# A change to a kernel

A Trainium2 kernel in raw Bass. Each change is traced through the code before it is run; then its result is given, and at the end why.

## The inputs

From the reference program:

~~~python
kernel_name = 'mk_xattn_seq_d1_seqx_r2_432b35'
~~~

The reference program's inputs, by name, type and shape:

~~~text
x: float32 [16, 256, 512]
ctx_1024: float32 [16, 256, 512]
fside_BxSx2_0: float32 [16, 256, 2]
fside_BxS2x2_0: float32 [16, 256, 2]
mask_BxS2_bf1: bool [16, 256]
L0_xattn_q_norm_g: float32 [512]
L0_xattn_q_norm_b: float32 [512]
L0_xattn_kv_norm_g: float32 [512]
L0_xattn_kv_norm_b: float32 [512]
L0_xattn_in_proj_w: float32 [1536, 512]
L0_xattn_in_proj_b: float32 [1536]
L0_xattn_out_proj_w: float32 [512, 512]
L0_xattn_out_proj_b: float32 [512]
L0_xattn_spatial_scale: float32 [16]
L0_xattn_spatial_offset: float32 [16]
L0_xattn_mlp_norm_g: float32 [512]
L0_xattn_mlp_norm_b: float32 [512]
L0_xattn_mlp_w1: float32 [2048, 512]
L0_xattn_mlp_b1: float32 [2048]
L0_xattn_mlp_w2: float32 [512, 2048]
L0_xattn_mlp_b2: float32 [512]
~~~

## The kernel

This version passes the check below. Parts that the changes do not touch are left out, as marked.

~~~python
import itertools
from contextlib import ExitStack
import concourse.bass as bass
from concourse import mybir
F32 = mybir.dt.float32
F16 = mybir.dt.float16
BF16 = mybir.dt.bfloat16
U8 = mybir.dt.uint8
ALU = mybir.AluOpType
ACT = mybir.ActivationFunctionType
AX = mybir.AxisListType
P = 128
# ... lines 13 to 21 left out
class Gate:
    def __init__(self, engine):
        self.engine, self.reached = engine, {}
    def wait_ge(self, sem, value):
        if value > self.reached.get(id(sem), 0):
            self.reached[id(sem)] = value
            self.engine.wait_ge(sem, value)
# ... lines 29 to 31 left out
def build_block(nc, x, ctx, tok_xy, q_xy, mask, w_qkv, w_o, w_1, w_2, cols, b_o, b_2, sp_scale, sp_offset, out, w2_dram):
    B, L, D = x.shape
    T = ctx.shape[1]
# ... lines 35 to 38 left out
    LC, TC = L // P, T // P
    HG, HPG = H // 4, 4
    MT = FF // P
# ... lines 42 to 45 left out
    assert (B, L, T, D, HD, KT, HG, MT) == (16, 256, 256, 512, 32, 4, 4, 16)
    es = ExitStack()
    with es:
        ARENA, ARENA_END = 16512, 229344
        at, top = {}, [ARENA]
        def sb(name, shape, dt, off=None):
            size = mybir.dt.size(dt)
            for n in shape[1:]:
                size *= n
            if off is None:
                off = top[0]
                top[0] += (size + 31) // 32 * 32
                assert top[0] <= ARENA_END, (name, top[0])
            at[name] = off
            return nc.alloc_sbuf_tensor_at(name, shape, dt, offset=off)
        SOFT_RING, NAT_RING, PT_RING, STACK_RING, DIST_RING, X1_RING, U_RING, HID_RING, W2_RING = 6, 4, 6, 2, 2, 6, 2, 2, 3
        CH, XT_RING, C_STAGES = 4, 3, 3
# ... lines 63 to 65 left out
        q_neg = sb("q_neg", [P, B * LC * 2], F32)
# ... lines 67 to 75 left out
        row_inv = sb("row_inv", [P, SOFT_RING, LC], F32)
        sums = sb("sums", [P, 17], F32)
        ssq = sb("ssq", [P, 16], F32)
        w_ssq = sb("w_ssq", [P, 2, KT], F32)
        mix = sb("mix", [P, 3], F32)
        bias_d = sb("bias_d", [P, 9], F32)
        norm2 = sb("norm2", [P, 13], F32)
        norm = sb("norm", [P, 13], F32)
        inv = sb("inv", [P, 13], F32)
        gain = sb("gain", [P, 3, KT], F32)
        gain_1 = sb("gain_1", [P, 4, KT], F32)
        b_scale = sb("b_scale", [P, 2], F32)
        factor = sb("factor", [P, 5], F32)
        up_scale = sb("up_scale", [P, 4], F32)
        w_2_scale = sb("w_2_scale", [P, 4], F32)
        hid_norm = sb("hid_norm", [P, 2, 4], F32)
        hid_scale = sb("hid_scale", [P, 4], F32)
        one = sb("one", [P, 1], F32)
        bias_qkv = sb("bias_qkv", [P, 3 * KT], F32)
        bias_1 = sb("bias_1", [P, MT], F32)
        b_o_sb = sb("b_o", [P, D], F32)
        b_2_sb = sb("b_2", [P, D], F32)
        w_sec = [sb(f"w_{n}", [P, 2, KT, D], F16) for n in "qkvo"]
        w_1_sb = sb("w_1", [P, 2, KT, FF], F16)
        w_2_sb = sb("w_2", [P, W2_RING, 2, D], F16)
        raw = sb("raw", [P, 4, D], F32)
        x1_n = sb("x1_n", [P, D], F32)
        x_nat = sb("x_nat", [P, 2, 2, D], F16)
        xT = sb("xT", [P, XT_RING, 2, 2 * KT, P], F16)
        qk_parts = sb("qk_parts", [P, 3, 3, L], F16)
        stack = sb("stack", [P, STACK_RING, HPG, 2, L], F16)
        soft = sb("soft", [P, SOFT_RING, LC, T], F32)
        p_nat = sb("p_nat", [P, NAT_RING, 2, LC, T], F16)
        pT = sb("pT", [P, PT_RING, 2 * LC * TC, P], F16)
        v_parts = sb("v_parts", [P, 2, TC, 2, D], F16)
        dist = sb("dist", [P, DIST_RING, LC, T], F32)
        attnT = sb("attnT", [P, 2, 2, HG, L], F16)
# ... lines 113 to 118 stand in the diff
        w_stage = [sb(f"w_stage{i}", [P, KT, D], F32, at["w_1"] + i * KT * D * 4) for i in range(4)]
        c_stage = [sb(f"c_stage{i}", [P, KT, D], F32, off) for i, off in enumerate((at["u"], at["hid"], at["hT"]))]
        square_out = sb("square_out", [P, KT * D], F32, at["x1"])
        half_out = sb("half_out", [P, 2, D], BF16, at["h_nat"] + 2 * D * 2)
        mask_f32 = sb("mask_f32", [B, T], F32, at["x1"] + (KT + 1) * D * 4 + 4 * T)
        sq = sb("sq", [P, LC, T], F32, at["x1_n"])
        row_kv = sb("row_kv", [1, D], F32, at["x1"] + KT * D * 4)
        row_q = sb("row_q", [1, D], F32, at["h_nat"] + 2 * D * 2)
        rows_1 = sb("rows_1", [P, D], F32, at["x1"] + (KT + 1) * D * 4)
        bias_v = sb("bias_v", [P, KT, P], F32, at["x1"] + KT * D * 4)
        mask_u8 = sb("mask_u8", [B, T], U8, at["x1"] + (KT + 1) * D * 4)
        cols_sq = sb("cols_sq", [P, cols.shape[1]], F32, at["x1"] + (KT + 1) * D * 4 + T)
        mask_row = sb("mask_row", [B, T], F16, at["x1"] + (KT + 1) * D * 4 + 2 * T)
        def bank(name):
            return es.enter_context(nc.psum_tensor(name, [P, 512], F32))
        ps_s = bank("ps_s")
        ps_pv = bank("ps_pv")
        ps_qk = bank("ps_qk")
        ps_vo = bank("ps_vo")
        ps_up = [bank("ps_up0"), bank("ps_up1")]
        ps_down = [bank("ps_down0"), bank("ps_down1")]
        def sem(name):
            return es.enter_context(nc.semaphore(name))
        def sems(name, count):
            return [sem(f"{name}{i}") for i in range(count)]
        DMA = 16
        G_Q, B_Q, G_KV, B_KV, B_IN, G_M, B_M, B_1 = 0, 4, 8, 12, 16, 28, 32, 36
        SEC_Q, SEC_K, SEC_V, SEC_O = range(4)
        ITEM, GROUP, BATCH = 1, HPG, H
        W1, W2 = range(2)
        N_CHUNKS = MT // CH
        ALL, FIRST = 20, 32
        def by_scalar(i):
            return i < FIRST and (i % 2 == 1 or i >= ALL)
        def n_scalar(i):
            return sum(by_scalar(k) for k in range(min(i + 1, FIRST)))
        def n_phi(i):
            return i + 1 - n_scalar(i)
        UP = 31
        DOWN = UP + 6
        N_STEPS = B * MT
        FIRST_SLOT, LAST_SLOT = -32, DOWN + N_STEPS + 4
        s_cols, s_small, s_bo, s_b2, s_mask, s_id = [sem(n) for n in ("s_cols", "s_small", "s_bo", "s_b2", "s_mask", "s_id")]
        s_raw, s_st, s_ag, s_ve, s_rs, s_ap = sems("s_raw", 4), sem("s_st"), sem("s_ag"), sem("s_ve"), sem("s_rs"), sem("s_ap")
        s_xhi, s_xlo, s_xt = sem("s_xhi"), sem("s_xlo"), sems("s_xt", 4)
        s_qk, s_qkhi, s_qklo, s_stack = sem("s_qk"), sem("s_qkhi"), sem("s_qklo"), sems("s_stack", STACK_RING)
        s_v, s_vhi, s_vlo = sem("s_v"), sem("s_vhi"), sem("s_vlo")
        s_xy, s_sq, s_d2, s_dist, s_mrow = sem("s_xy"), sem("s_sq"), sem("s_d2"), sem("s_dist"), sem("s_mrow")
        s_bias, s_score, s_max, s_exp, s_one, s_inv, s_phi, s_plo = [
            sem(n) for n in ("s_bias", "s_score", "s_max", "s_exp", "s_one", "s_inv", "s_phi", "s_plo")]
        s_pnorm, s_phi_odd = sem("s_pnorm"), sem("s_phi_odd")
        s_pt, s_pv, s_ahi, s_alo = sems("s_pt", PT_RING), sem("s_pv"), sem("s_ahi"), sem("s_alo")
        s_res, s_xbo, s_o, s_x1, s_xb2 = sems("s_res", X1_RING), sem("s_xbo"), sem("s_o"), sem("s_x1"), sem("s_xb2")
        s_hst, s_hag, s_hve, s_hrs, s_hap = [sem(n) for n in ("s_hst", "s_hag", "s_hve", "s_hrs", "s_hap")]
        s_hhi, s_hlo, s_ht = sem("s_hhi"), sem("s_hlo"), sems("s_ht", 2)
        s_m1, s_u, s_gelu, s_hidhi, s_hidlo, s_m2, s_out = [
            sem(n) for n in ("s_m1", "s_u", "s_gelu", "s_hidhi", "s_hidlo", "s_m2", "s_out")]
        s_w2, s_store = sems("s_w2_", W2_RING), sems("s_store", X1_RING)
        s_w, s_wk, s_wq, s_wc = sems("s_w", 2), sems("s_wk", KT), sems("s_wq", KT), [sems(f"s_wc{i}_", 2) for i in range(C_STAGES)]
        s_colsq, s_colsum, s_wsq, s_tot, s_mix, s_n2, s_pow, s_gs, s_cst = [
            sem(n) for n in ("s_colsq", "s_colsum", "s_wsq", "s_tot", "s_mix", "s_n2", "s_pow", "s_gs", "s_cst")]
        s_whi, s_wlo, s_w2st, s_invw, s_wh = sem("s_whi"), sem("s_wlo"), sems("s_w2st", W2_RING), sem("s_invw"), sem("s_wh")
        s_mkept, s_tv, s_brow, s_bcol, s_brow_o, s_bo_all = sem("s_mkept"), sem("s_tv"), sem("s_brow"), sem("s_bcol"), sem("s_brow_o"), sem("s_bo_all")
        s_row, s_rowd, s_rowd_1 = sem("s_row"), sems("s_rowd", 3), sem("s_rowd_1")
        ID_ONES, ID_HALF, ID_FILL, ID_STACK = 1, 3, 4, 6
        AT = {SEC_K: 0, SEC_Q: 1, SEC_V: 2, SEC_O: 3}
        N_W, AT_W1, AT_W2 = 12, 4, 8
        WSQ = (KT, 2 * KT, 2 * KT + 1, 2 * KT + 2)
        BIAS_K, BIAS_Q, BIAS_V, BIAS_1 = 2, 4, 5, 6
        GS = list(itertools.accumulate((2, 4, 1, 2) + (1, 1, 1, 2) + (1, 1, 1, 1)))
        GS_ALL = GS[-1] + 2
        GAINED_Q = GS[0] + 2
        TOTAL = (-30, -28, -4, -2) + tuple(range(0, 32, 4))
        NORM = (-28, -25, -3, -1) + tuple(range(1, 33, 4))
        GAIN = (-27, -24, -3, 0) + tuple(range(2, 34, 4))
        ROW_K, ROW_Q, ROW_V, ROW_1 = 1, 2, 3, 4
        def n_piece(n, k):
            return 4 + KT * n + k + 1
        def n_hi(w, k):
            return KT * w + k + 1
        def n_tile(b, n):
            return 4 * b + n + 1
        def n_half(b, tt):
            return 2 * b + tt + 1
        def n_pair(b, which):
            return 2 * b + which + 1
        def n_qk(G, which):
            return 2 * G + which + 1
        def n_stack(G):
            return DMA * (HPG * (G // STACK_RING + 1) + G // HG + 1)
        def n_pt(i):
            return DMA * (i // PT_RING + 1)
        QK_PROJ = -7
        V_PROJ, O_PROJ, H_APPLY = (0, 4), (23, 25), (25, 27)
        vo_uses = []
        for slot in range(FIRST_SLOT, LAST_SLOT):
            for tt in range(2):
                vo_uses += [("v", b, tt) for b in due(slot, V_PROJ[tt], BATCH, B)]
                vo_uses += [("o", b, tt) for b in due(slot, O_PROJ[tt], BATCH, B)]
        vo_before = dict(zip(vo_uses[1:], vo_uses))
        def vo_empty(use):
            if use not in vo_before:
                return s_vlo, 0
            kind, b, n = vo_before[use]
            return {"v": (s_vlo, n_half(b, n)), "o": (s_x1, n_half(b, n))}[kind]
        x_rows = x.rearrange("b (c p) d -> (b c) p d", p=P)
        c_rows = ctx.rearrange("b (c p) d -> (b c) p d", p=P)
        out_rows = out.rearrange("b (c p) d -> (b c) p d", p=P)
        ps_bias = {SEC_K: ps_down[0], SEC_Q: ps_down[1], SEC_V: ps_down[0]}
        ps_bias_1, ps_tot = ps_up[1], ps_up[0]
        MIX = {0: 0, 1: 1, 2: 0, 4: 2, 5: 2, 6: 2, 7: 2}
        def of_tensor(w):
            return slice(13 + w, 14 + w)
        fill = attnT[:, 0, HI, 0:2, :]
        mask_kept = stack[97:97 + B, 0, 0, 0, :]
        def pair(which):
            return slice(2 * which, 2 * which + 2)
        def at_tile(slot, steady, *early):
            for b, slots in enumerate(early):
                yield from ((b, n) for n in range(4) if slot == slots[n])
            for n in range(4):
                for b in due(slot, steady[n] + BATCH * len(early), BATCH, B - len(early)):
                    yield b + len(early), n
        def at_pair(slot, steady, *early):
            for b, slots in enumerate(early):
                yield from ((b, which) for which in range(2) if slot == slots[which])
# ... lines 245 to 255 stand in the diff
            return 1 - G % 2
        def qk_of(G, which):
            place = 1 if which else 2 * (G % 2)
            his = slice(1, 3) if which else slice(0, 2)
            return ps_qk[:, which * L:(which + 1) * L], qk_parts[:, his, place, :], qk_parts[:, 0 if which else 2, place, :]
        def qk_bias(G, which):
            sec = SEC_Q if which else SEC_K
            return bias_qkv[:, sec * KT + G % HG:sec * KT + G % HG + 1]
        def w_src(sec):
            src = w_o if sec == SEC_O else w_qkv[:, sec * D:(sec + 1) * D]
            return src.rearrange("(k p) n -> p k n", p=P)
        def c_half(n, half_of):
            if n < N_CHUNKS:
                rows = w_1[2 * half_of * P:(2 * half_of + 2) * P, n * D:(n + 1) * D]
            else:
                m = KT * (n - N_CHUNKS) + 2 * half_of
                rows = w_2[m * P:(m + 2) * P, :]
            return rows.rearrange("(k p) n -> p k n", p=P)
        def staged(n, k):
            return c_stage[n % C_STAGES][:, k, :]
        def n_staged(n):
            return DMA * (n // C_STAGES + 1)
        def w2_stage(s):
            return w_2_sb[:, s % W2_RING, :, :].bitcast(F32).rearrange("p w n -> p (w n)")
        def sync_program(engine):
            e, gate = engine, Gate(engine)
            def load_tile(b, n):
# ... lines 283 to 291 stand in the diff
                gate.wait_ge(s_score, 4 * (G - STACK_RING) + 4)
                gate.wait_ge(s_id, ID_STACK)
                for j in range(HPG):
                    src = qk_parts[32 * j:32 * j + 32, :, G % 2:G % 2 + 2, :].rearrange("p r w l -> p r (w l)")
                    dst = stack[0:96, ring, j, :, :].rearrange("p w l -> p (w l)")
                    e.dma_start(dst, src).then_inc(s_stack[ring], DMA)
                if G % HG < STACK_RING:
                    gate.wait_ge(s_mkept, DMA)
                    src = mask_kept[b:b + 1, :].rearrange("p (o t) -> p o t", o=1).to_broadcast([1, HPG, T])
# ... lines 301 to 306 stand in the diff
                e.dma_start_transpose(pT[:, i % PT_RING, :, :], src).then_inc(s_pt[i % PT_RING], DMA)
            def bias_turn(sec):
                gate.wait_ge(s_row, AT[sec] + 1)
                e.dma_start(bias_qkv[:, sec * KT:(sec + 1) * KT], (row_q if sec == SEC_Q else row_kv)[:]).then_inc(s_rowd[sec], DMA)
            def bias_turn_1():
                gate.wait_ge(s_row, ROW_1)
                for c in range(N_CHUNKS):
                    e.dma_start(bias_1[:, c * CH:(c + 1) * CH], rows_1[32 * c:32 * c + 1, :]).then_inc(s_rowd_1, DMA)
            def keep_mask():
                gate.wait_ge(s_mrow, 2)
                e.dma_start(mask_kept, mask_row[:]).then_inc(s_mkept, DMA)
            def x_turn(b, n):
                gate.wait_ge(s_xlo, n_tile(b, n))
                if n < 2:
                    gate.wait_ge(s_qk, n_qk(4 * (b - 2) + 3, 1))
                else:
                    gate.wait_ge(s_qk, n_qk(4 * (b - 1) + 3, 0))
                    gate.wait_ge(s_v, n_half(b - 1, 1))
                e.dma_start_transpose(xT_of(b, n // 2)[:, n % 2, :, :], x_nat[:, n % 2, :, :].rearrange("p w d -> p (w d)")).then_inc(s_xt[n], DMA)
            def h_turn(b, tt):
                gate.wait_ge(s_hlo, n_half(b, tt))
                gate.wait_ge(s_m1, MT * (b - 1))
                gate.wait_ge(s_wlo, n_piece(2 * N_CHUNKS - 3, KT - 1))
                e.dma_start_transpose(hT[:, b % 2, tt, :, :], h_nat[:, tt, :, :].rearrange("p w d -> p (w d)")).then_inc(s_ht[tt], DMA)
            def load_residual(t):
                ring = t % X1_RING
                gate.wait_ge(s_wsq, WSQ[3])
                gate.wait_ge(s_brow_o, 1)
                if t >= KT:
                    gate.wait_ge(s_rowd_1, N_CHUNKS * DMA)
                gate.wait_ge(s_store[ring], DMA * (t // X1_RING))
                e.dma_start(x1[:, ring, :], x_rows[t]).then_inc(s_res[ring], DMA)
            def load_w2(s):
                ring = s % W2_RING
                gate.wait_ge(s_w2st[ring], DMA * ((MT - 1 - ring) // W2_RING + 1))
                gate.wait_ge(s_m2, s - W2_RING + 1)
                e.dma_start(w2_stage(s), w2_dram[s % MT]).then_inc(s_w2[ring], DMA)
            def store_out(t):
                gate.wait_ge(s_out, t + 1)
                e.dma_start(out_rows[t], x1[:, t % X1_RING, :]).then_inc(s_store[t % X1_RING], DMA)
            def load_weight(sec):
                e.dma_start(w_stage[sec][:], w_src(sec)).then_inc(s_w[sec - SEC_V], DMA)
            def load_quarters(sec):
                for k in range(KT):
                    e.dma_start(w_stage[sec][:, k, :], w_src(sec)[:, k, :]).then_inc((s_wk if sec == SEC_K else s_wq)[k], DMA)
            def load_chunk(n, half_of):
                if n >= C_STAGES:
                    gate.wait_ge(s_wlo, n_piece(n - C_STAGES, 2 * half_of + 1))
                    gate.wait_ge(s_brow, 3 + min(n - C_STAGES + 1, N_CHUNKS))
                dst = c_stage[n % C_STAGES][:, 2 * half_of:2 * half_of + 2, :]
                e.dma_start(dst, c_half(n, half_of)).then_inc(s_wc[n % C_STAGES][half_of], DMA)
            def store_w2(s):
                gate.wait_ge(s_wlo, n_piece(N_CHUNKS, s))
                e.dma_start(w2_dram[s], w2_stage(s)).then_inc(s_w2st[s % W2_RING], DMA)
            def load_small():
                e.dma_start(scale_neg[:], sp_scale.to_broadcast([P, H])).then_inc(s_small, DMA)
                e.dma_start(offset_sb[:], sp_offset.to_broadcast([P, H])).then_inc(s_small, DMA)
                e.dma_start(q_neg[:], q_xy).then_inc(s_small, DMA)
            def load_mask():
                e.dma_start(mask_u8[:], mask).then_inc(s_mask, DMA)
            def load_out_bias():
                e.dma_start(b_o_sb[:], b_o.to_broadcast([P, D])).then_inc(s_bo, DMA)
            def load_mlp_bias():
                e.dma_start(b_2_sb[:], b_2.to_broadcast([P, D])).then_inc(s_b2, DMA)
            for slot in range(FIRST_SLOT, LAST_SLOT + 1):
                if slot == -32:
                    e.dma_start(cols_sb[:], cols).then_inc(s_cols, DMA)
                for sec, at_slot in ((SEC_K, -31), (SEC_Q, -29)):
                    if slot == at_slot:
                        load_quarters(sec)
                for sec, at_slot in ((SEC_V, -25), (SEC_O, -14)):
                    if slot == at_slot:
                        load_weight(sec)
                if slot == -28:
# ... lines 381 to 386 stand in the diff
                    load_mlp_bias()
                for sec, at_slot in ((SEC_K, -25), (SEC_Q, -24), (SEC_V, 1)):
                    if slot == at_slot:
                        bias_turn(sec)
                if slot == 18:
                    bias_turn_1()
                if slot == -4:
                    keep_mask()
                for G in due(slot, QK_PROJ + 4, GROUP, N_HG):
                    stack_copies(G)
                for i in due(slot, 4, ITEM, N_ITEMS):
                    p_turn(i)
                for b, n in at_tile(slot, (-18, -17, -9, -8), (-27, -26, -20, -19), (5, 6, 8, 9), (14, 15, 23, 24)):
                    x_turn(b, n)
                for tt in range(LC):
                    for b in due(slot, H_APPLY[tt] + 2, BATCH, B):
                        h_turn(b, tt)
                for s in due(slot, 20, ITEM, MT):
                    store_w2(s)
                for s in due(slot, DOWN - 2, ITEM, N_STEPS):
# ... lines 407 to 413 stand in the diff
                        load_residual(2 * b + tt)
                    for b in due(slot, DOWN + MT + 2 + tt, BATCH, B):
                        store_out(2 * b + tt)
                for step in due(slot, -6, 2 * ITEM, 2 * N_CHUNKS * 2):
                    load_chunk(*divmod(step, 2))
            for ring in range(X1_RING):
                last = (N_TILES - 1 - ring) // X1_RING
                e.wait_ge(s_store[ring], DMA * (last + 1))
        def tensor_program(engine):
            e, gate = engine, Gate(engine)
            def weight_bias(sec):
                gate.wait_ge(s_cols, DMA)
                b_ln = B_Q if sec == SEC_Q else B_KV
                if sec == SEC_V:
                    gate.wait_ge(s_row, ROW_K)
                for k in range(KT):
                    if sec == SEC_V:
                        gate.wait_ge(s_w[0], DMA)
                    else:
                        gate.wait_ge((s_wk if sec == SEC_K else s_wq)[k], DMA)
                    mm = e.matmul(ps_bias[sec][0:1, :], cols_sb[:, b_ln + k:b_ln + k + 1], w_stage[sec][:, k, :],
                                  start=(k == 0), stop=(k == KT - 1))
                mm.then_inc(s_brow)
            def w1_bias(c, k):
                gate.wait_ge(s_wc[c % C_STAGES][k // 2], n_staged(c))
                mm = e.matmul(ps_bias_1[32 * c:32 * c + 1, :], cols_sb[:, B_M + k:B_M + k + 1], staged(c, k),
                              start=(k == 0), stop=(k == KT - 1))
                if k == KT - 1:
                    mm.then_inc(s_brow)
            def value_bias_out():
                gate.wait_ge(s_bcol, BIAS_V)
                gate.wait_ge(s_w[1], DMA)
                for k in range(KT):
                    mm = e.matmul(ps_down[0][:], bias_v[:, k, :], w_stage[SEC_O][:, k, :], start=(k == 0), stop=(k == KT - 1))
                mm.then_inc(s_brow_o)
            def column_totals():
                gate.wait_ge(s_colsum, 1)
                gate.wait_ge(s_id, ID_ONES)
                e.matmul(ps_tot[:, 0:13], one[:].to_broadcast([P, P]), sums[:, 0:13], start=True, stop=True).then_inc(s_tot)
            def total(w):
                gate.wait_ge(s_mix, 4)
                gate.wait_ge(s_n2, w)
                factors = (mix[:, MIX[w]:MIX[w] + 1] if w in MIX else one[:]).to_broadcast([P, P])
# ... lines 457 to 469 left out
            def qk_project():
                for G in range(N_HG):
                    b, hg = divmod(G, HG)
                    for which, sec in ((0, SEC_K), (1, SEC_Q)):
# ... lines 474 to 477 left out
                        for k in range(KT):
                            for wp, xp in PASSES:
# ... lines 480 to 484 left out
                                yield
            def vo_project():
                for use in vo_uses:
# ... lines 488 to 495 left out
                    for k in range(KT):
                        for xp, wp in PASSES:
# ... lines 498 to 506 left out
                            yield
            def scores(i):
# ... lines 509 to 512 left out
                for lc in range(LC):
                    mm = e.matmul(ps_s[:, lc * T:(lc + 1) * T], stack[0:97, ring, j, query, lc * P:(lc + 1) * P],
                                  stack[0:97, ring, j, 1 - query, :], start=True, stop=True)
                mm.then_inc(s_score)
            def attend(G):
# ... lines 518 to 523 left out
                for n, (tc, pp, vp) in enumerate(rounds):
                    for j in range(HPG):
                        h = hg * HPG + j
                        mm = e.matmul(ps_pv[32 * j:32 * j + 32, 0:L], v_parts[:, b % 2, tc, vp, h * HD:(h + 1) * HD],
                                      pT[:, (4 * G + j) % PT_RING, pp * LC * TC + tc:(pp + 1) * LC * TC:TC, :],
                                      start=(n == 0), stop=(n == len(rounds) - 1))
                mm.then_inc(s_pv)
            def mlp_up(s):
                b, m = divmod(s, MT)
                for tt in range(LC):
                    gate.wait_ge(s_ht[tt], DMA * (b + 1))
# ... lines 535 to 617 left out
        def scalar_program(engine):
            e, gate = engine, Gate(engine)
            def columns_square():
                gate.wait_ge(s_cols, DMA)
                e.activation(cols_sq[:], cols_sb[:], ACT.Square).then_inc(s_colsq)
            def quarter_squares(sec):
                for k in range(KT):
                    gate.wait_ge((s_wk if sec == SEC_K else s_wq)[k], DMA)
                    gate.wait_ge(s_wsq, KT * AT[sec] - KT + k + 1)
                    e.activation(square_out[:, k * D:(k + 1) * D], w_stage[sec][:, k, :], ACT.Square,
                                 accum_out=w_ssq[:, AT[sec], k:k + 1]).then_inc(s_wsq)
            def weight_square(sec):
# ... lines 630 to 632 left out
                e.activation(square_out[:], w_stage[sec][:].rearrange("p k n -> p (k n)"), ACT.Square,
                             accum_out=sums[:, of_tensor(w)]).then_inc(s_wsq)
            def half_square(n, half_of):
# ... lines 636 to 638 left out
                e.activation(half_out[:], c_stage[n % C_STAGES][:, 2 * half_of:2 * half_of + 2, :], ACT.Square,
# ... lines 640 to 664 left out
                gate.wait_ge(s_gs, GS[AT_W2 + c])
                gate.wait_ge(s_w2st[s % W2_RING], DMA * (s // W2_RING))
                e.activation(w_2_sb[:, s % W2_RING, HI, :], staged(N_CHUNKS + c, m), ACT.Copy, scale=w_2_scale[:, c:c + 1]).then_inc(s_whi)
            def v_hi(b, tt):
                gate.wait_ge(s_v, n_half(b, tt))
                gate.wait_ge(s_pv, 4 * (b - 2) + 4)
                e.activation(v_parts[:, b % 2, tt, HI, :], ps_vo[:], ACT.Copy).then_inc(s_vhi)
            def qk_hi(G, which):
                gate.wait_ge(s_qk, n_qk(G, which))
                read_by = G - 1 if which else G - 2
                if read_by >= 0:
                    gate.wait_ge(s_stack[read_by % STACK_RING], n_stack(read_by))
                gate.wait_ge(s_bcol, BIAS_Q if which else BIAS_K)
                src, hi, _ = qk_of(G, which)
                twice = src.rearrange("p (o l) -> p o l", o=1).to_broadcast([P, 2, L])
                e.activation(hi, twice, ACT.Identity, bias=qk_bias(G, which)).then_inc(s_qkhi)
            def exps(i):
                ring = i % SOFT_RING
                gate.wait_ge(s_one, (i - SOFT_RING) // 2 + 1)
                for lc in range(LC):
                    gate.wait_ge(s_max, 2 * i + lc + 1)
                    e.activation(soft[:, ring, lc, :], soft[:, ring, lc, :], ACT.Exp, scale=-1.0, bias=neg_max[:, ring, lc:lc + 1],
                                 accum_out=row_sum[:, ring, lc:lc + 1]).then_inc(s_exp)
            def scaled_sums(k):
                pair_of = slice(2 * k % SOFT_RING, 2 * k % SOFT_RING + 2)
                gate.wait_ge(s_exp, 4 * k + 4)
                gate.wait_ge(s_inv, k - SOFT_RING // 2 + 1)
                e.activation(row_one[:, pair_of, :], row_sum[:, pair_of, :], ACT.Copy, scale=1.0 / P_SCALE).then_inc(s_one)
            def p_hi_odd(i):
                nat, ring = i % NAT_RING, i % SOFT_RING
                gate.wait_ge(s_pnorm, n_scalar(i))
                if i >= NAT_RING:
                    gate.wait_ge(s_pt[(i - NAT_RING) % PT_RING], n_pt(i - NAT_RING))
                e.activation(p_nat[:, nat, HI, :, :], soft[:, ring, :, :], ACT.Copy).then_inc(s_phi_odd)
            def attn_hi(G):
                b, hg = divmod(G, HG)
                gate.wait_ge(s_pv, G + 1)
                gate.wait_ge(s_o, n_half(b - 2, 1))
                e.activation(attnT[:, b % 2, HI, hg, :], ps_pv[:, 0:L], ACT.Copy, scale=1.0 / P_SCALE).then_inc(s_ahi)
            def dist_square(b, c):
                gate.wait_ge(s_xy, DMA * (b + 1))
                gate.wait_ge(s_cst, 1)
                gate.wait_ge(s_bias, H * (b - DIST_RING + 1))
                gate.wait_ge(s_d2, b)
                gate.wait_ge(s_hlo, 2 * (b - 2))
# ... lines 710 to 716 stand in the diff
                e.activation(d, d, ACT.Sqrt).then_inc(s_dist)
            def up_out(s):
                chunk, i = divmod(s, CH)
                gate.wait_ge(s_m1, s + 1)
                gate.wait_ge(s_hidlo, chunk - U_RING + 1)
                gate.wait_ge(s_gs, GS[AT_W1 + 3])
                gate.wait_ge(s_bcol, BIAS_1)
                gate.wait_ge(s_wlo, n_piece(2 * N_CHUNKS - 2, KT - 1))
                e.activation(u[:, chunk % U_RING, i, :], ps_up[s % 2][:, 0:L], ACT.Identity, scale=up_scale[:, chunk % N_CHUNKS:chunk % N_CHUNKS + 1],
                             bias=bias_1[:, s % MT:s % MT + 1]).then_inc(s_u)
            def mlp_gelu(chunk):
                gate.wait_ge(s_u, CH * (chunk + 1))
                tile = u[:, chunk % U_RING, :, :]
                e.activation(tile, tile, ACT.Gelu).then_inc(s_gelu)
            for slot in range(FIRST_SLOT, LAST_SLOT + 1):
                if slot == -32:
                    columns_square()
                for k in due(slot, 2, 2, N_ITEMS // 2):
                    scaled_sums(k)
                for which in range(2):
                    for G in due(slot, QK_PROJ + 2 * which + 1, GROUP, N_HG):
                        qk_hi(G, which)
                for G in due(slot, 10, GROUP, N_HG):
                    if slot >= UP:
                        attn_hi(G)
                for i in due(slot, 3, ITEM, N_ITEMS):
                    if by_scalar(i):
                        p_hi_odd(i)
                for i in due(slot, 0, ITEM, N_ITEMS):
                    exps(i)
                for G in due(slot, 10, GROUP, N_HG):
                    if slot < UP:
                        attn_hi(G)
                for s in due(slot, UP, ITEM, N_STEPS):
                    up_out(s)
                for tt in range(TC):
                    for b in due(slot, V_PROJ[tt] + 2, BATCH, B):
                        v_hi(b, tt)
                for sec, at_slot in ((SEC_K, -26), (SEC_Q, -24), (SEC_V, 0)):
                    if slot == at_slot:
                        bias_row(sec)
                if slot == 17:
                    bias_rows_1()
                for sec, at_slot in ((SEC_K, -25), (SEC_Q, -20), (SEC_V, -3)):
                    if slot == at_slot:
                        weight_hi(sec, range(KT))
                for half_of in due(slot, 1, ITEM, 2):
                    weight_hi(SEC_O, range(2 * half_of, 2 * half_of + 2))
                for sec, at_slot in ((SEC_K, -31), (SEC_Q, -30)):
                    if slot == at_slot:
# ... lines 767 to 779 stand in the diff
                for step in due(slot, 2, ITEM, MT):
                    w1_hi(*divmod(step, KT))
                for s in due(slot, 18, ITEM, MT):
# ... lines 783 to 789 stand in the diff
            def column_sums():
                gate.wait_ge(s_colsq, 1)
                e.tensor_reduce(sums[:, 0:13], cols_sq[:].rearrange("p (s k) -> p s k", k=KT), AX.X, ALU.add).then_inc(s_colsum)
            def mix_columns():
                gate.wait_ge(s_tot, 1)
                for n, (g, shift) in enumerate(((2, 3), (0, 1), (7, 8))):
                    e.scalar_tensor_tensor(out=mix[:, n:n + 1], in0=ps_tot[:, shift:shift + 1], scalar=1.0 / D, in1=sums[:, g:g + 1],
                                           op0=ALU.mult, op1=ALU.add).then_inc(s_mix)
                e.tensor_scalar(bias_d[:], ps_tot[:, 4:13], 1.0 / D, None, ALU.mult).then_inc(s_mix)
            def square_norm(w):
                gate.wait_ge(s_tot, w + 2)
                mine, square = norm2[:, w:w + 1], ps_tot[:, of_tensor(w)]
                if w in MIX:
                    bias = {AT[s]: s for s in (SEC_K, SEC_Q, SEC_V)}.get(w, 5 + w - AT_W1)
                    gate.wait_ge(s_mix, 4)
                    e.tensor_scalar(mine, square, bias_d[:, bias:bias + 1], TINY, ALU.add, ALU.max).then_inc(s_n2)
                else:
                    e.tensor_scalar(mine, square, TINY, None, ALU.max).then_inc(s_n2)
            def gains(w):
                gate.wait_ge(s_pow, w + 1)
                mine, my_inv = norm[:, w:w + 1], inv[:, w:w + 1]
                e.reciprocal(my_inv, mine).then_inc(s_invw)
                gate.wait_ge(s_invw, w + 1)
                if w < AT[SEC_O]:
                    sec = {AT[s]: s for s in (SEC_K, SEC_Q, SEC_V)}[w]
                    g = G_Q if sec == SEC_Q else G_KV
                    e.tensor_scalar(gain[:, sec, :], cols_sb[:, g:g + KT], my_inv, W_SCALE, ALU.mult, ALU.mult).then_inc(s_gs)
                    if sec != SEC_V:
                        e.tensor_scalar(b_scale[:, sec:sec + 1], my_inv, A_SCALE, None, ALU.mult).then_inc(s_gs)
                elif w == AT[SEC_O]:
                    e.tensor_scalar(factor[:, 2:3], my_inv, W_SCALE_WIDE, None, ALU.mult).then_inc(s_gs)
                    e.scalar_tensor_tensor(out=factor[:, 3:4], in0=mine, scalar=1.0 / (A_SCALE * W_SCALE_WIDE),
                                           in1=norm[:, AT[SEC_V]:AT[SEC_V] + 1], op0=ALU.mult, op1=ALU.mult).then_inc(s_gs)
                elif w < AT_W2:
                    c = w - AT_W1
                    e.tensor_scalar(gain_1[:, c, :], cols_sb[:, G_M:G_M + KT], my_inv, W_SCALE_WIDE, ALU.mult, ALU.mult).then_inc(s_gs)
                    if c == N_CHUNKS - 1:
                        e.tensor_scalar(up_scale[:], norm[:, AT_W1:AT_W2], 1.0 / (H_SCALE * W_SCALE_WIDE), None, ALU.mult).then_inc(s_gs)
# ... lines 828 to 850 left out
            def small_negate():
                gate.wait_ge(s_small, 3 * DMA)
                e.tensor_scalar(q_neg[:], q_neg[:], -1.0, None, ALU.mult).then_inc(s_cst)
# ... lines 854 to 864 left out
            def bias_v_spread():
# ... lines 866 to 871 left out
                e.tensor_copy(bias_v[:], bias_qkv[:, part].rearrange("p (k o) -> p k o", o=1).to_broadcast([P, KT, P])).then_inc(s_bcol)
# ... lines 873 to 899 left out
            def masks():
                gate.wait_ge(s_mask, DMA)
                e.tensor_scalar(mask_f32[:], mask_u8[:], 0.0, -3.0e38, ALU.is_equal, ALU.mult).then_inc(s_mrow)
                gate.wait_ge(s_mrow, 1)
                e.tensor_scalar(mask_row[:], mask_f32[:], 3.0e38, None, ALU.mult).then_inc(s_mrow)
# ... lines 905 to 931 left out
            def score_max(i):
# ... lines 933 to 937 left out
                for lc in range(LC):
                    e.tensor_tensor_reduce(soft[:, ring, lc, :], ps_s[:, lc * T:(lc + 1) * T], soft[:, ring, lc, :], factor[:, 0:1],
# ... lines 940 to 1069 left out
        def gpsimd_program(engine):
# ... lines 1071 to 1088 left out
            def h_apply(b, tt):
# ... lines 1090 to 1092 left out
                gate.wait_ge(s_d2, min(b + 3, B))
# ... lines 1094 to 1101 left out
            def h_hi(b, tt):
                gate.wait_ge(s_hap, n_half(b, tt))
                gate.wait_ge(s_ht[tt], DMA * b)
# ... lines 1105 to 1107 left out
            def dist_sum(b):
                gate.wait_ge(s_sq, 4 * b + 4)
                d = dist[:, b % DIST_RING, :, :]
                e.tensor_tensor(d, d, sq[:], ALU.add).then_inc(s_d2)
# ... lines 1112 to 1125 left out
            def bias_tile(i):
                b, h = divmod(i, H)
                gate.wait_ge(s_dist, b + 1)
# ... lines 1129 to 1145 left out
                tile = x1[:, t % X1_RING, :]
                gate.wait_ge(s_hap, t + 1)
                gate.wait_ge(s_b2, DMA)
                e.tensor_tensor(tile, tile, b_2_sb[:], ALU.add).then_inc(s_xb2)
            e.memset(one[:], 1.0).then_inc(s_id)
            e.memset(half[:, 0, :], 0.5).then_inc(s_id)
            e.memset(half[:, 1, :], -0.5).then_inc(s_id)
            gate.wait_ge(s_id, ID_HALF)
            e.memset(fill, 1.0).then_inc(s_id)
            gate.wait_ge(s_id, ID_FILL)
            for ring in range(STACK_RING):
                e.memset(stack[96:97, ring, :, query_side(ring), :], 1.0).then_inc(s_id)
            gate.wait_ge(s_id, ID_STACK)
            for slot in range(FIRST_SLOT, LAST_SLOT + 1):
                for w in range(AT_W1):
                    if slot == NORM[w]:
                        norm_root(w)
                if slot == 32:
                    norm_root(N_W)
                for b, which in at_pair(slot, (-28, -16), (-30, -28), (3, 5), (11, 16)):
                    norm_rstd(b, which)
                for b, n in at_tile(slot, (-27, -24, -16, -15), (-30, -29, -28, -25), (3, 4, 5, 6), (11, 12, 16, 17)):
                    norm_apply(b, n)
                for b, n in at_tile(slot, (-20, -19, -11, -10), (-30, -29, -28, -25), (3, 4, 6, 7), (12, 13, 21, 22)):
                    x_hi(b, n)
                for tt in range(LC):
                    for b in due(slot, H_APPLY[tt] + 1, BATCH, B):
                        h_hi(b, tt)
                for i in due(slot, -2, ITEM, N_ITEMS):
                    bias_tile(i)
                for i in due(slot, 2, ITEM, N_ITEMS):
                    if by_scalar(i):
                        p_normalise(i)
                    else:
                        p_hi(i)
                for w in range(AT_W1, N_W):
                    if slot == NORM[w]:
# ... lines 1183 to 1189 stand in the diff
                for tt in range(LC):
                    for b in due(slot, (20, 23)[tt], BATCH, B):
                        add_b_o(2 * b + tt)
                    for b in due(slot, (29, 40)[tt], BATCH, B):
                        add_b_2(2 * b + tt)
                    for b in due(slot, H_APPLY[tt], BATCH, B):
                        h_rstd(b, tt)
                        h_apply(b, tt)
        block = es.enter_context(nc.Block())
        block.sync(sync_program)
        block.scalar(scalar_program)
        block.vector(vector_program)
        block.gpsimd(gpsimd_program)
        block.tensor(tensor_program)
def kernel(**inputs):
    import numpy as np
    import concourse.bacc as bacc
    from concourse.bass_utils import run_bass_kernel_spmd
    a = {k.replace("L0_xattn_", ""): np.asarray(v) for k, v in inputs.items()}
    x = a["x"]
    B, L, D = x.shape
    def columns(v):
        return v.reshape(-1, P).T
    lay = {
        "x": x,
        "ctx": a["ctx_1024"],
        "tok_xy": a["fside_BxS2x2_0"].transpose(0, 2, 1),
        "q_xy": a["fside_BxSx2_0"].reshape(-1, P, 2).transpose(1, 0, 2).reshape(P, -1),
        "mask": a["mask_BxS2_bf1"].view(np.uint8),
        "w_qkv": a["in_proj_w"].T,
        "w_o": a["out_proj_w"].T,
        "w_1": a["mlp_w1"].T,
        "w_2": a["mlp_w2"].T,
        "cols": np.concatenate([columns(a[n]) for n in (
            "q_norm_g", "q_norm_b", "kv_norm_g", "kv_norm_b", "in_proj_b", "mlp_norm_g", "mlp_norm_b", "mlp_b1")], axis=1),
        "b_o": a["out_proj_b"].reshape(1, -1),
        "b_2": a["mlp_b2"].reshape(1, -1),
# ... lines 1227 to 1238 left out
~~~

## The check

Each version is built for the chip and then run in the instruction-level simulator with its race detector on. The run must end, and the outputs must be finite and agree with the reference within bounds. A version can fail by a data race, a semaphore race, a deadlock, NaN or inf, wrong values, a read of memory that it has not written, or a refusal by the build. The simulator fills memory that was never written with NaN and refuses most reads of bytes that still belong to an earlier tile.

## Change 1, to the kernel above

~~~diff
--- before.py
+++ after.py
@@ -113,6 +113,7 @@
         x1 = sb("x1", [P, X1_RING, D], F32)
         h_nat = sb("h_nat", [P, 2, 2, D], F16)
         tok_rows = sb("tok_rows", [P, 2, T], F32, at["h_nat"])
+        tok_rows_1 = sb("tok_rows_1", [P, 2, T], F32, at["pT"])
         hT = sb("hT", [P, 2, 2, 2 * KT, P], F16)
         u = sb("u", [P, U_RING, CH, L], F32)
         hid = sb("hid", [P, HID_RING, CH, 2, L], F16)
@@ -245,11 +246,11 @@
             for which in range(2):
                 for b in due(slot, steady[which] + BATCH * len(early), BATCH, B - len(early)):
                     yield b + len(early), which
-        def after_first(slot, steady, second):
-            if slot == second:
-                yield 1
+        def later(slot, steady):
             for b in due(slot, steady + BATCH, BATCH, B - 2):
                 yield b + 2
+        def tok_of(b):
+            return tok_rows_1 if b == 1 else tok_rows
         def xT_of(b, which):
             return xT[:, (2 * b + which) % XT_RING, :, :, :]
         def query_side(G):
@@ -283,9 +284,10 @@
                 gate.wait_ge(s_xlo, n_tile(b - 1, n))
                 e.dma_start(raw[:, n, :], (c_rows if n < 2 else x_rows)[b * 2 + n % 2]).then_inc(s_raw[n], DMA)
             def load_coordinates(b):
-                gate.wait_ge(s_sq, 4 * b)
-                gate.wait_ge(s_ht[0], DMA * (b - 2))
-                e.dma_start(tok_rows[:], tok_xy[b:b + 1].to_broadcast([P, 2, T])).then_inc(s_xy, DMA)
+                if b >= 2:
+                    gate.wait_ge(s_sq, 4 * b)
+                    gate.wait_ge(s_ht[0], DMA * (b - 2))
+                e.dma_start(tok_of(b)[:], tok_xy[b:b + 1].to_broadcast([P, 2, T])).then_inc(s_xy, DMA)
             def stack_copies(G):
                 b, ring = G // HG, G % STACK_RING
                 gate.wait_ge(s_qklo, n_qk(G, 1))
@@ -301,6 +303,7 @@
                     e.dma_start(stack[96:97, ring, :, 1 - query_side(G), :], src).then_inc(s_stack[ring], DMA)
             def p_turn(i):
                 gate.wait_ge(s_plo, i + 1)
+                gate.wait_ge(s_sq, 8)
                 if i >= PT_RING:
                     gate.wait_ge(s_pv, (i - PT_RING) // 4 + 1)
                 src = p_nat[:, i % NAT_RING, :, :, :].rearrange("p w c t -> p (w c t)")
@@ -381,6 +384,7 @@
                     load_small()
                     load_mask()
                     load_coordinates(0)
+                    load_coordinates(1)
                 if slot == 0:
                     load_out_bias()
                 if slot == 6:
@@ -407,7 +411,7 @@
                     load_w2(s)
                 for b, n in at_tile(slot, (-33, -32, -21, -20), (-32, -32, -30, -30), (-2, -1, 2, 3), (6, 7, 11, 12)):
                     load_tile(b, n)
-                for b in after_first(slot, -3, 1):
+                for b in later(slot, -3):
                     load_coordinates(b)
                 for tt in range(LC):
                     for b in due(slot, 18 + tt, BATCH, B):
@@ -710,7 +714,7 @@
                 for lc in range(LC):
                     dst = (dist[:, b % DIST_RING, lc, :], sq[:, lc, :])[c]
                     col = (b * LC + lc) * 2 + c
-                    e.activation(dst, tok_rows[:, c, :], ACT.Square, bias=q_neg[:, col:col + 1]).then_inc(s_sq)
+                    e.activation(dst, tok_of(b)[:, c, :], ACT.Square, bias=q_neg[:, col:col + 1]).then_inc(s_sq)
             def dist_sqrt(b):
                 gate.wait_ge(s_d2, b + 1)
                 d = dist[:, b % DIST_RING, :, :]
@@ -767,13 +771,16 @@
                         quarter_squares(sec)
                 if slot == -6:
                     dist_sqrt(0)
+                    dist_sqrt(1)
                 for sec, at_slot in ((SEC_V, -6), (SEC_O, -4)):
                     if slot == at_slot:
                         weight_square(sec)
                 for c in range(2):
                     if slot == -22:
                         dist_square(0, c)
-                    for b in after_first(slot, -1 + c, 7 + c):
+                    if slot == -12:
+                        dist_square(1, c)
+                    for b in later(slot, -1 + c):
                         dist_square(b, c)
                 for step in due(slot, -3, 2 * ITEM, 2 * N_CHUNKS * 2):
                     half_square(*divmod(step, 2))
@@ -783,7 +790,7 @@
                     w2_hi(s)
                 for chunk in due(slot, UP + CH - 1, CH, B * N_CHUNKS):
                     mlp_gelu(chunk)
-                for b in after_first(slot, 2, 10):
+                for b in later(slot, 2):
                     dist_sqrt(b)
         def vector_program(engine):
             e, gate = engine, Gate(engine)
@@ -1183,7 +1190,9 @@
                         norm_root(w)
                 if slot == -22:
                     dist_sum(0)
-                for b in after_first(slot, 1, 9):
+                if slot == -12:
+                    dist_sum(1)
+                for b in later(slot, 1):
                     dist_sum(b)
                 for chunk in due(slot, UP + CH, CH, B * N_CHUNKS):
                     hid_hi(chunk)
~~~

### Trace

1. Hunks in order, without judgement.
 - Allocation: new `tok_rows_1`, [P, 2, 256] F32, 2048 bytes per partition at `at["pT"]`.
 - Helpers: `after_first` becomes `later` (b = 2 and up only); `tok_of(b)` gives `tok_rows_1` for b == 1, else `tok_rows`.
 - `load_coordinates`: the waits on `s_sq` and `s_ht[0]` now apply only for b >= 2; the destination is `tok_of(b)`; the increment is still `s_xy`.
 - `p_turn`: new wait `s_sq >= 8` on the sync queue.
 - Sync slot -28: `load_coordinates(1)` directly after `load_coordinates(0)`.
 - Sync steady loop: `later(slot, -3)`.
 - Scalar: `dist_square` reads `tok_of(b)`.
 - Scalar: `dist_sqrt(1)` at slot -6, `dist_square(1, c)` at slot -12, the rest through `later`.
 - GpSimd: `dist_sum(1)` at slot -12, the rest through `later`.

2. Space and overlay. `pT` is [P, 6, 8, 128] F16, which is 12288 bytes, so one ring entry is 8*128*2 = 2048 bytes. `tok_rows_1` covers exactly ring entry 0. `pT` is allocated before `h_nat`, so `at["pT"]` exists by then. An explicit offset does not advance `top`, so the arena does not grow. The printed overlays use `w_1`, `u`, `hid`, `hT`, `x1`, `h_nat` and `x1_n`, and none of them covers `pT`.

3. Can `p_turn(0)` overwrite `tok_rows_1` too early? Its transpose writes `pT[:, 0]` at slot 4. `dist_square` increments `s_sq` once per lc, so twice per (b, c) call and four times per b. Value 8 therefore means all four reads of b = 0 and all four of b = 1 are complete, since all increments come from ScalarE. The reads for b = 1 need `s_xy >= 32`, the full sum of both loads, so the DMA write into that entry has landed too. The new wait `gate.wait_ge(s_sq, 8)` closes this hazard. Entries 6, 12 and onward come later on the same sync queue, behind that wait.

4. Can the new wait deadlock? `p_turn(0)` at slot 4 needs `dist_square(1, 1)` in scalar slot -12. That call waits for `s_d2 >= 1`, given by `dist_sum(0)` in GpSimd slot -22, which needs `s_sq >= 4` from scalar slot -22. `dist_sum(1)` at GpSimd -12 needs `s_sq >= 8`, and `dist_sqrt(1)` at scalar -6 needs `s_d2 >= 2`. Each producer stands at an earlier slot, or in the same slot with no printed reverse dependency. No cycle appears.

5. `sq` and `dist` for b = 1. `sq` is single and lies on `x1_n`. Before writing it, `dist_square(1, c)` waits for `s_d2 >= 1`, which `dist_sum(0)` gives after reading `sq`. `dist[:, 1]` is a different ring entry from `dist[:, 0]`. The wait `H * (b - DIST_RING + 1)` is 0 for b = 1, and this is that entry's first use. `dist_sum(1)` then waits for 8. The chain closes on `s_d2` and `s_sq`.

6. `tok_rows` for b = 2. With H = 16, `later(slot, -3)` yields b = 2 at slot 13. The load waits for `s_sq >= 8`, past the last read of b = 0, and for `s_ht[0] >= 0`, which is trivial. Its reader in `dist_square(2, 0)` waits for `s_xy >= 48`. At b = 15 the load waits for `s_sq >= 60`, which follows the reads of b = 14, and those waited for the load of b = 14. From b = 2 onward only one coordinate load is in flight at a time.

7. Is that also true of the first two loads? At slot -28 the sync program runs `load_coordinates(0)` then `load_coordinates(1)`. For both, `if b >= 2:` is false, so nothing is waited on. Each DMA ends with `.then_inc(s_xy, DMA)`. Before the change, b = 1 waited for `s_sq >= 4`. That required the scalar reads of b = 0, and those required `s_xy >= 16`, so the first load had landed before the second was issued. The removed wait was what separated their increments.

8. Who waits between the two totals? `dist_square(0, c)` at scalar slot -22 has `gate.wait_ge(s_xy, DMA * (b + 1))`, which is 16 for b = 0, while the two loads together bring 32. The Trainium skill's page on DMA states that one DMA's increment is the sum of separate per-engine increments and that completion is not FIFO per issuing engine. It warns that with two DMAs in flight on one semaphore, a wait can pass on the second's early completions before the first has fully landed. For example, 10 increments from load 0 and 6 from load 1 make 16 while part of `tok_rows` is still unwritten.

9. Could another wait order load 0 before that read? The other printed waits are `s_cst >= 1` (from `small_negate`, which needs the three `s_small` DMAs), `s_bias >= -16`, `s_d2 >= 0` and `s_hlo >= -4`. None depends on the coordinate loads. Being ahead on the same SP queue does not keep the two loads' increments on `s_xy` apart either. The gap from slot -28 to -22 is program position, not an ordering edge. The wait for 16 can therefore be met by different increments, and the suspicion stands.

10. Does the same pattern occur harmlessly nearby? `s_small` also takes three unordered DMAs, but `small_negate` waits for the full `3 * DMA`. `s_rowd_1` is likewise waited on at the full `N_CHUNKS * DMA`. Wait value 32 for b = 1 is sound for the same reason. Only the wait at 16 is partial.

11. Operands. The new scalar reads are SBUF F32 with a [P, 1] bias, the same form as before. The new DMA writes SBUF from a broadcast DRAM source. Nothing illegal is printed.

12. Weighing. The overlay on `pT` was the riskiest new placement, and the `s_sq >= 8` wait closes it. The fault is the shared `s_xy` with two loads in flight and a wait at 16. It is present on every schedule as a missing order, and it is met first, at scalar slot -22. An early read of `tok_rows` would be its consequence, but the ambiguous wait itself is the earlier violation. The forecast is a semaphore race on `s_xy`.

Verdict before the run: it fails with a semaphore race (chance of passing: 5 in 100).

### Result

The version failed with a semaphore race.

~~~text
SemaphoreRace: Activation (I-2244) waits for semaphore $129 s_xy >= 16, which can be met by SP (I-147) (incremented it to 16) and also by SP (I-148) (incremented it to 32): on hardware the wait may pass after either.
~~~

## Trying a fix

Steps 7 to 9 found this fault: SP's I-147 and I-148 are the coordinate loads of batches 0 and 1, and Activation's I-2244 is the wait for 16. Each load in flight needs its own `s_xy`; alternating two by batch parity supplies that.

~~~diff
--- before.py
+++ after.py
@@ -165,5 +165,5 @@
         s_qk, s_qkhi, s_qklo, s_stack = sem("s_qk"), sem("s_qkhi"), sem("s_qklo"), sems("s_stack", STACK_RING)
         s_v, s_vhi, s_vlo = sem("s_v"), sem("s_vhi"), sem("s_vlo")
-        s_xy, s_sq, s_d2, s_dist, s_mrow = sem("s_xy"), sem("s_sq"), sem("s_d2"), sem("s_dist"), sem("s_mrow")
+        s_xy, s_sq, s_d2, s_dist, s_mrow = sems("s_xy", 2), sem("s_sq"), sem("s_d2"), sem("s_dist"), sem("s_mrow")
         s_bias, s_score, s_max, s_exp, s_one, s_inv, s_phi, s_plo = [
             sem(n) for n in ("s_bias", "s_score", "s_max", "s_exp", "s_one", "s_inv", "s_phi", "s_plo")]
@@ -288,5 +288,5 @@
                     gate.wait_ge(s_sq, 4 * b)
                     gate.wait_ge(s_ht[0], DMA * (b - 2))
-                e.dma_start(tok_of(b)[:], tok_xy[b:b + 1].to_broadcast([P, 2, T])).then_inc(s_xy, DMA)
+                e.dma_start(tok_of(b)[:], tok_xy[b:b + 1].to_broadcast([P, 2, T])).then_inc(s_xy[b % 2], DMA)
             def stack_copies(G):
                 b, ring = G // HG, G % STACK_RING
@@ -707,5 +707,5 @@
                 e.activation(attnT[:, b % 2, HI, hg, :], ps_pv[:, 0:L], ACT.Copy, scale=1.0 / P_SCALE).then_inc(s_ahi)
             def dist_square(b, c):
-                gate.wait_ge(s_xy, DMA * (b + 1))
+                gate.wait_ge(s_xy[b % 2], DMA * (b // 2 + 1))
                 gate.wait_ge(s_cst, 1)
                 gate.wait_ge(s_bias, H * (b - DIST_RING + 1))
~~~

Batches 0 and 1 now count on different semaphores. Each later load waits for `s_sq >= 4 * b`, so the previous load of its parity has been waited for and read. The count rises by one; the printed declarations leave room below 256 if the numbering starts near 100. A left-out use of `s_xy` or a hidden overlay race on `pT` remains possible, but the printed waits make both unlikely. Chance of passing: 90 in 100.

The patched version passed the check.

The pass confirms that the parity split removes the race; the version was not run on a chip. It cures the fault: load 0 counts alone to 16 on `s_xy[0]`, load 1 on `s_xy[1]`. Both loads still go out in slot -28, so no overlap is given up, only one more semaphore is used. A semaphore for each load is one cure, not the only one: a wait for the full 32 before the reads of batch 0 would also leave no partial total, at the price of holding those reads for load 1. That no left-out line uses `s_xy` was a guess. The numbering start near 100 fits the message: it gives `s_xy` as $129, and 29 semaphores are declared before it.

## Why change 1 failed

The deciding rule is in the message and in the Trainium skill's DMA page: increments from two DMAs in flight on one semaphore mix. Before the change, `gate.wait_ge(s_sq, 4 * b)` held load 1 until the squares of batch 0 were done, and those had waited for load 0. A chip is exposed too: the skill page reports stale data read on trn2 in this pattern, so `tok_rows` could be read before load 0 has fully landed.

The trace in hindsight. The forecast was right. Steps 7 and 8 decided it. Step 9 holds against the printed waits: `s_cst` depends on the three `s_small` DMAs, and the others are at or below 0 for b = 0, so none orders load 0.

The 2048-byte overlay, the `s_sq` value 8, slot 13 for b = 2 and the 48 on `s_xy` for b = 2 in the failing version all recount.

The patched version keeps the `pT` overlay and the `s_sq >= 8` wait in `p_turn`, so its pass settles for the simulator the doubts of steps 3 to 5. Step 4's claim that no cycle appears rests on printed lines only: the coordinate chain itself is printed, but neighbours such as `h_apply` and `score_max` are partly left out.

To carry over. When a load is moved ahead so that two DMAs on one semaphore are in flight together, check every wait for a partial total, and look at which removed wait used to keep the second DMA back until the first had been consumed.
